# A change to a kernel

A Trainium2 kernel in raw Bass. Each change is traced through the code before it is run; then its result is given, and at the end why.

## The inputs

From the reference program:

~~~python
kernel_name = 'mk_gnn_resnorm_d1_gnn_r8_99b27d'
_drawn_inputs = setup_inputs
def setup_inputs(seed: int=0):
    np.random.seed(seed)
    _w = jnp.asarray
    def _rec_inputs():
        import jax
        import jax.numpy as jnp
        _gk = jax.random.key(seed)
        x = -0.0003713 + 1 * jax.random.normal(jax.random.fold_in(_gk, 1), (6250, 128), jnp.float32)
        _s = jax.random.randint(jax.random.fold_in(_gk, 2), (100000,), 0, 6250, jnp.int32)
        _d = jax.random.randint(jax.random.fold_in(_gk, 3), (100000,), 0, 6250, jnp.int32)
        _loop = jnp.arange(6250, dtype=jnp.int32)
        src = jnp.concatenate([_s, _d, _loop])
        dst = jnp.concatenate([_d, _s, _loop])
        _o = jnp.argsort(dst, stable=True)
        src = src[_o]
        dst = dst[_o]
        edge_attr_128 = 5.93493e-05 + 1.00006 * jax.random.normal(jax.random.fold_in(_gk, 11), (206250, 128), jnp.float32)
        return (x, src, dst, edge_attr_128)
    x, src, dst, edge_attr_128 = _rec_inputs()
    def _L0_gnn_setup():
        import jax, jax.numpy as jnp
        import numpy as np
        N_NODES = 12500
        N_EDGES = 75000
        HIDDEN = 128
        key = jax.random.key(seed)
        ks = jax.random.split(key, 12)
        s = 0.05
        x = jax.random.normal(ks[0], (N_NODES, HIDDEN), dtype=jnp.float32)
        edge_index = jax.random.randint(ks[1], (2, N_EDGES), 0, N_NODES, dtype=jnp.int64)
        edge_features = jax.random.normal(ks[2], (N_EDGES, HIDDEN), dtype=jnp.float32)
        global_feat = jax.random.normal(ks[3], (1, HIDDEN), dtype=jnp.float32)
        W_c = jax.random.normal(ks[4], (3 * HIDDEN, HIDDEN), dtype=jnp.float32) * s
        b_c = jnp.zeros((HIDDEN,), dtype=jnp.float32)
        W1 = jax.random.normal(ks[5], (HIDDEN, HIDDEN), dtype=jnp.float32) * s
        b1 = jnp.zeros((HIDDEN,), dtype=jnp.float32)
        W2 = jax.random.normal(ks[6], (HIDDEN, HIDDEN), dtype=jnp.float32) * s
        b2 = jnp.zeros((HIDDEN,), dtype=jnp.float32)
        W3 = jax.random.normal(ks[7], (HIDDEN, HIDDEN), dtype=jnp.float32) * s
        b3 = jnp.zeros((HIDDEN,), dtype=jnp.float32)
        return {'x': x, 'edge_index': edge_index, 'edge_features': edge_features, 'global_feat': global_feat, 'W_c': W_c, 'b_c': b_c, 'W1': W1, 'b1': b1, 'W2': W2, 'b2': b2, 'W3': W3, 'b3': b3}
    _L0_gnn_all = _L0_gnn_setup()
    _L0_gnn_in = {k: v for k, v in _L0_gnn_all.items() if k in ('global_feat', 'W_c', 'b_c', 'W1', 'b1', 'W2', 'b2', 'W3', 'b3')}
    del _L0_gnn_all
    return {'x': x, 'src': src, 'dst': dst, 'edge_attr_128': edge_attr_128, 'L0_gnn_global_feat': _L0_gnn_in['global_feat'], 'L0_gnn_W_c': _L0_gnn_in['W_c'], 'L0_gnn_b_c': _L0_gnn_in['b_c'], 'L0_gnn_W1': _L0_gnn_in['W1'], 'L0_gnn_b1': _L0_gnn_in['b1'], 'L0_gnn_W2': _L0_gnn_in['W2'], 'L0_gnn_b2': _L0_gnn_in['b2'], 'L0_gnn_W3': _L0_gnn_in['W3'], 'L0_gnn_b3': _L0_gnn_in['b3']}
def setup_inputs(seed=0):
    import zlib
    import numpy as np
    out = dict(_drawn_inputs(seed))
    spreads = {'L0_gnn_b_c': (0.0, 0.8),
     'L0_gnn_b1': (0.0, 0.8),
     'L0_gnn_b2': (0.0, 0.303),
     'L0_gnn_b3': (0.0, 0.1)}
    factors = {}
    for name, (base, spread) in spreads.items():
        noise = np.random.default_rng([zlib.crc32(name.encode()), seed]).standard_normal(out[name].shape)
        drawn = base * np.exp(spread * noise) if base else spread * noise
        out[name] = jnp.asarray(drawn.astype(out[name].dtype))
    for name, factor in factors.items():
        out[name] = (out[name] * factor).astype(out[name].dtype)
    return out
~~~

## The kernel

This version passes the check below.

~~~python
import concourse.bass as bass
from concourse import mybir
from contextlib import ExitStack
def gnn_edge_sum_mlp_layernorm(nc, x, xT, src, feats, glob, W_c, b_c, W1, b1, W2, b2, W3, b3, out):
    fp32, bf16, i32 = mybir.dt.float32, mybir.dt.bfloat16, mybir.dt.int32
    ALU = mybir.AluOpType
    ACT = mybir.ActivationFunctionType
    P = 128
    N, D = x.shape
    E = src.shape[0]
    COLS = E // P
    REST = E - COLS * P
    TILES = COLS + 1
    QUAD = 4
    GROUP = 8
    QG = GROUP // QUAD
    SLOTS = 4
    BODIES = TILES // (SLOTS * GROUP)
    LEFT = TILES - BODIES * SLOTS * GROUP
    TAIL = [min(GROUP, LEFT - t) // QUAD for t in range(0, LEFT, GROUP)]
    PADDED = (BODIES * SLOTS + len(TAIL)) * GROUP
    TABLES = 4
    ORDER = [0, 0, 0, 0, 1, 0, 1, 0, 1, 2, 0, 1, 2, 0, 1, 2, 3, 1, 2, 3, 1, 2, 3, 2, 3, 1, 3, 2, 3, 2, 3, 3]
    NP_ = 125
    NT = N // NP_
    ROWS = P * NT
    assert NP_ * NT == N and ROWS >= N + P and LEFT % QUAD == 0 and QG == 2 and len(TAIL) == 2
    assert len(ORDER) == SLOTS * GROUP and all(ORDER.count(k) == len(ORDER) // TABLES for k in range(TABLES))
    EPS = 1e-5
    feats_v = feats[0:COLS * P, :].rearrange("(p t) f -> p (t f)", t=COLS)
    src_v = src[0:COLS * P].rearrange("(p t) -> p t", t=COLS)
    tables = [nc.dram_tensor(f"node_table{k}", (ROWS, D), fp32, kind="Internal").ap() for k in range(TABLES)]
    tables_v = [t.rearrange("(p t) f -> p (t f)", t=NT) for t in tables]
    out_v = out.rearrange("(p t) f -> p (t f)", t=NT)
    ctx = ExitStack()
    with ctx:
        def sb(name, shape, dt=fp32):
            return ctx.enter_context(nc.sbuf_tensor(name, shape, dt))
        def sem(name):
            return ctx.enter_context(nc.semaphore(name))
        ids_i = sb("ids_i", [P, PADDED], i32)
        code_i = sb("code_i", [P, PADDED], mybir.dt.uint16)
        code16 = code_i[:, :].bitcast(mybir.dt.float16)
        code_f = sb("code_f", [P, PADDED])
        to_spare = sb("to_spare", [P, PADDED])
        code_now = sb("code_now", [P, SLOTS, GROUP], mybir.dt.float16)
        feat = sb("feat", [P, SLOTS, GROUP * D])
        parts = sb("parts", [P, 2, 3, GROUP * D], bf16)
        rest = sb("rest", [P, 2, GROUP * D])
        same = sb("same", [P, 2, QUAD * P], bf16)
        rows = sb("rows", [P, SLOTS, GROUP * D])
        moved = sb("moved", [P, SLOTS, GROUP])
        index = sb("index", [P, SLOTS, GROUP], i32)
        zeros = sb("zeros", [P, 10 * D])
        ident = sb("ident", [P, P])
        ident16 = sb("ident16", [P, P], mybir.dt.float16)
        spare_i = sb("spare_i", [P, 1], i32)
        spare_f = sb("spare_f", [P, 1])
        power_i = sb("power_i", [P, 1], i32)
        power = power_i[:, :].bitcast(fp32)
        power16 = sb("power16", [P, 1], bf16)
        limit = sb("limit", [P, 1])
        wc = sb("wc", [P, 3, D])
        w1 = sb("w1", [P, D])
        w2 = sb("w2", [P, D])
        w3 = sb("w3", [P, D])
        wcT = sb("wcT", [P, 2, D])
        wxa = sb("wxa", [P, 2, D])
        col_glob = sb("col_glob", [P, 1])
        col_bc = sb("col_bc", [P, 1])
        col_b1 = sb("col_b1", [P, 1])
        col_b2 = sb("col_b2", [P, 1])
        const_c = sb("const_c", [P, 1])
        const_1 = sb("const_1", [P, 1])
        b3row = sb("b3row", [1, D])
        b3all = sb("b3all", [P, D])
        ones = sb("ones", [1, P])
        eps = sb("eps", [P, 1])
        xn = sb("xn", [NP_, NT * D])
        xt = sb("xt", [P, NT * NP_])
        CH = 4
        chunks = [(c, min(CH, NT - c)) for c in range(0, NT, CH)]
        NCH = len(chunks)
        aggT = sb("aggT", [P, 2, CH * NP_])
        act_a = sb("act_a", [P, 2, 2, CH * NP_])
        act_z = sb("act_z", [P, 2, 2, CH * NP_])
        act_h = sb("act_h", [P, 2, 2, CH * NP_])
        stats = sb("stats", [P, 2, CH, 6])
        mv = sb("mv", [P, 2, CH, 2])
        var = sb("var", [P, 2, CH])
        logv = sb("logv", [P, 2, CH])
        guess = sb("guess", [P, 2, CH])
        newt = sb("newt", [P, 2, 3, CH])
        TSLOTS = 4
        assert 2 * TABLES * CH * D == SLOTS * GROUP * D and 4 * CH * D == 2 * GROUP * D
        tab = [buf[:, 2 * h:2 * h + 2, :].rearrange("p a (k n) -> p (a k) n", k=2)
               for buf in (rows, feat) for h in range(2)]
        half = rest[:, :, :].rearrange("p s (h n) -> p s h n", h=2)
        ps = ctx.enter_context(nc.psum_tensor("ps", [P, 8, 512], fp32))
        SPREAD, SUMS, COUNTS = 0, 2, 4
        TURN, LIN1, LIN2, LIN3 = 0, 2, 4, 6
        zeros_set = sem("zeros_set")
        ones_set = sem("ones_set")
        pads_set = sem("pads_set")
        consts_a = sem("consts_a")
        consts_set = sem("consts_set")
        spare_set = sem("spare_set")
        ident_cast = sem("ident_cast")
        ids_loaded = sem("ids_loaded")
        codes_made = sem("codes_made")
        codes_read = sem("codes_read")
        codes_staged = sem("codes_staged")
        spare_made = sem("spare_made")
        top_ready = sem("top_ready")
        rest_ready = sem("rest_ready")
        mid_ready = sem("mid_ready")
        low_ready = sem("low_ready")
        rest_zeroed = sem("rest_zeroed")
        ids_spread = sem("ids_spread")
        same_ready = sem("same_ready")
        summed = sem("summed")
        rows_ready = sem("rows_ready")
        moved_ready = sem("moved_ready")
        index_ready = sem("index_ready")
        weights_loaded = sem("weights_loaded")
        x_loaded = sem("x_loaded")
        turned_w = sem("turned_w")
        turned_w_copied = sem("turned_w_copied")
        const_c_done = sem("const_c_done")
        const_c_ready = sem("const_c_ready")
        folded = sem("folded")
        folded_ready = sem("folded_ready")
        const_1_done = sem("const_1_done")
        const_1_ready = sem("const_1_ready")
        b3_spread = sem("b3_spread")
        b3_ready = sem("b3_ready")
        xb_ready = sem("xb_ready")
        half_a = sem("half_a")
        half_b = sem("half_b")
        turned = sem("turned")
        aggT_ready = sem("aggT_ready")
        lin3_done = sem("lin3_done")
        resid_done = sem("resid_done")
        stats_done = sem("stats_done")
        aggr_done = sem("aggr_done")
        var_ready = sem("var_ready")
        logv_done = sem("logv_done")
        guess_ready = sem("guess_ready")
        newt_a = sem("newt_a")
        newt_b = sem("newt_b")
        newt_c = sem("newt_c")
        rstd_ready = sem("rstd_ready")
        normed = sem("normed")
        out_sent = sem("out_sent")
        feats_loaded = [sem(f"feats_loaded{s}") for s in range(SLOTS)]
        tables_zeroed = [sem(f"table_zeroed{k}") for k in range(TABLES)]
        table_settled = [sem(f"table_settled{k}") for k in range(TABLES)]
        tab_loaded = [sem(f"tab_loaded{s}") for s in range(TSLOTS)]
        lin_done = [sem(f"lin{n}_done") for n in (1, 2)]
        abs_done = [sem(f"abs{n}_done") for n in (1, 2)]
        exp_done = [sem(f"exp{n}_done") for n in (1, 2)]
        log_done = [sem(f"log{n}_done") for n in (1, 2)]
        hidden = [sem(f"hidden{n}_ready") for n in (1, 2)]
        def wait(eng, s, value):
            if not isinstance(value, int) or value > 0:
                eng.wait_ge(s, value)
        def over_groups(eng, do):
            for i in range(2):
                for s in range(SLOTS):
                    do(i, s, QG)
            with eng.Fori(2, BODIES) as i:
                for s in range(SLOTS):
                    do(i, s, QG)
            for s, quads in enumerate(TAIL):
                do(BODIES, s, quads)
        def groups(i, s, per=1):
            return i * (SLOTS * per) + s * per
        def is_last(i, s):
            return isinstance(i, int) and (i, s) == (BODIES, len(TAIL) - 1)
        def scatters(k, i, t):
            if isinstance(i, int) and i == 0:
                return ORDER[:t].count(k)
            return i * (SLOTS * GROUP // TABLES) + (t + TABLES - 1 - k) // TABLES
        def scattered_before(eng, i, s):
            if isinstance(i, int) and i == 0:
                return
            for k in range(TABLES):
                if isinstance(i, int) and i == 1:
                    wait(eng, table_settled[k], ORDER[:(s + 1) * GROUP].count(k) * 16)
                else:
                    eng.wait_ge(table_settled[k], groups(i, s + 1 - SLOTS, GROUP // TABLES * 16))
        block = ctx.enter_context(nc.Block())
        @block.sync
        def _(sp):
            sp.dma_start(ids_i[:, 0:COLS], src_v).then_inc(ids_loaded, 16)
            sp.wait_ge(pads_set, 1)
            sp.dma_start(ids_i[0:REST, COLS:TILES], src[COLS * P:E].rearrange("(p t) -> p t", t=1))\
              .then_inc(ids_loaded, 16)
            def load(i, s):
                sp.dma_start(feat[:, s, :], feats_v[:, bass.ds(groups(i, s, GROUP * D), GROUP * D)])\
                  .then_inc(feats_loaded[s], 16)
            load(0, 0)
            sp.wait_ge(zeros_set, 1)
            for k in range(TABLES):
                for j in range(0, NT, 10):
                    sp.dma_start(tables_v[k][:, j * D:(j + 10) * D], zeros[:, :])\
                      .then_inc(tables_zeroed[k], 16)
                if k + 1 < SLOTS:
                    load(0, k + 1)
            with sp.Fori(1, BODIES) as i:
                for s in range(SLOTS):
                    sp.wait_ge(rest_ready, groups(i, s + 1 - SLOTS))
                    load(i, s)
            for s, quads in enumerate(TAIL):
                sp.wait_ge(rest_ready, groups(BODIES, s + 1 - SLOTS))
                if not is_last(BODIES, s):
                    load(BODIES, s)
            n = (TAIL[-1] * QUAD - 1) * D
            at = groups(BODIES, s, GROUP * D)
            sp.dma_start(feat[:, s, 0:n], feats_v[:, at:at + n]).then_inc(feats_loaded[s], 16)
            sp.wait_ge(rest_zeroed, 1)
            sp.dma_start(feat[0:REST, s, n:n + D], feats[COLS * P:E, :]).then_inc(feats_loaded[s], 16)
            sp.dma_start(xn[:, :], x.rearrange("(p t) f -> p (t f)", t=NT)).then_inc(x_loaded, 16)
            sp.dma_start(xt[:, :], xT).then_inc(x_loaded, 16)
            for k in range(TABLES):
                sp.wait_ge(table_settled[k], TILES // TABLES * 16)
            def store(c):
                t0, nt = chunks[c]
                sp.wait_ge(normed, c + 1)
                for a, b in ((0, 112), (112, NP_)):
                    sp.dma_start(out_v[a:b, t0 * D:(t0 + nt) * D], xn[a:b, t0 * D:(t0 + nt) * D])\
                      .then_inc(out_sent, 16)
            for c, (t0, nt) in enumerate(chunks):
                wait(sp, half_a, c + 1 - TSLOTS)
                wait(sp, half_b, c + 1 - TSLOTS)
                for k in range(TABLES):
                    sp.dma_start(tab[c % TSLOTS][:, k, 0:nt * D], tables_v[k][:, t0 * D:(t0 + nt) * D])\
                      .then_inc(tab_loaded[c % TSLOTS], 16)
                if c >= 6:
                    store(c - 6)
            for c in range(NCH - 6, NCH):
                store(c)
            sp.wait_ge(out_sent, 32 * NCH)
        @block.gpsimd
        def _(pool):
            pool.iota(ids_i[:, COLS:PADDED], [[0, PADDED - COLS]], base=N, channel_multiplier=1)\
                .then_inc(pads_set, 1)
            pool.iota(spare_i[:, :], [[0, 1]], base=N, channel_multiplier=1).then_inc(consts_a, 1)
            pool.iota(power_i[:, :], [[0, 1]], base=(127 + 60) << 23, channel_multiplier=-(1 << 23))\
                .then_inc(consts_a, 1)
            pool.memset(ident[:, :], 0.0).then_inc(consts_a, 1)
            pool.wait_ge(consts_a, 3)
            pool.affine_select(out=ident[:, :], in_=ident[:, :], compare_op=ALU.not_equal, fill=1.0, base=0,
                               pattern=[[-1, P]], channel_multiplier=1).then_inc(consts_set, 1)
            def scatter(i, s, quads):
                pool.wait_ge(index_ready, groups(i, s + 1))
                for q in range(quads):
                    pool.wait_ge(rows_ready, groups(i, s, QG) + (q + 1))
                    for t in range(q * QUAD, (q + 1) * QUAD):
                        n = s * GROUP + t
                        first = isinstance(i, int) and i == 0
                        k = ORDER[n] if first else n % TABLES
                        if first and ORDER.index(k) == n:
                            pool.wait_ge(tables_zeroed[k], 16 * (NT // 10))
                        wait(pool, table_settled[k], scatters(k, i, n) * 16)
                        if not isinstance(i, int):
                            pool.nop(nofuse=True)
                        pool.indirect_dma_start(
                            tables[k], bass.IndirectOffsetOnAxis(ap=index[:, s, t:t + 1], axis=0),
                            rows[:, s, t * D:(t + 1) * D], None, compute_op=ALU.add)\
                            .then_inc(table_settled[k], 16)
            over_groups(pool, scatter)
            for c, (t0, nt) in enumerate(chunks):
                pool.wait_ge(tab_loaded[c % TSLOTS], 16 * TABLES * (c // TSLOTS + 1))
                wait(pool, turned, c - 1)
                pool.tensor_tensor(half[:, c % 2, 1, 0:nt * D], tab[c % TSLOTS][:, 2, 0:nt * D],
                                   tab[c % TSLOTS][:, 3, 0:nt * D], ALU.add).then_inc(half_b, 1)
        @block.vector
        def _(dve):
            dve.memset(zeros[:, :], 0.0).then_inc(zeros_set, 1)
            dve.memset(ones[:, :], 1.0).then_inc(ones_set, 1)
            dve.memset(eps[:, :], EPS).then_inc(ones_set, 1)
            dve.wait_ge(consts_a, 3)
            dve.tensor_copy(spare_f[:, :], spare_i[:, :]).then_inc(spare_set, 1)
            dve.tensor_scalar(limit[:, :], power, 2.5, None, ALU.mult).then_inc(spare_set, 1)
            dve.wait_ge(consts_set, 1)
            dve.tensor_copy(ident16[:, :], ident[:, :]).then_inc(ident_cast, 1)
            dve.tensor_copy(power16[:, :], power).then_inc(ident_cast, 1)
            dve.wait_ge(ids_loaded, 32)
            dve.tensor_scalar(code_i[:, :], ids_i[:, :], 1024.0, None, ALU.add).then_inc(codes_made, 1)
            def stage(i, s):
                dve.tensor_copy(code_now[:, s % SLOTS, :], code16[:, bass.ds(groups(i, s, GROUP), GROUP)])\
                   .then_inc(codes_staged, 1)
            dve.wait_ge(codes_made, 1)
            stage(0, 0)
            stage(0, 1)
            dve.tensor_copy(code_f[:, :], code16).then_inc(codes_read, 1)
            dve.wait_ge(spare_set, 2)
            dve.tensor_scalar(to_spare[:, :], ids_i[:, :], -1.0, spare_f[:, :], ALU.mult, ALU.add)\
               .then_inc(spare_made, 1)
            dve.wait_ge(codes_read, 1)
            dve.wait_ge(spare_made, 1)
            def split_rest(i, s, n):
                dve.wait_ge(top_ready, groups(i, s + 1))
                dve.tensor_tensor(rest[:, s % 2, 0:n], feat[:, s % SLOTS, 0:n], parts[:, s % 2, 0, 0:n],
                                  ALU.subtract).then_inc(rest_ready, 1)
            def split_low(i, s, n):
                dve.wait_ge(mid_ready, groups(i, s + 1))
                dve.tensor_tensor(parts[:, s % 2, 2, 0:n], rest[:, s % 2, 0:n], parts[:, s % 2, 1, 0:n],
                                  ALU.subtract).then_inc(low_ready, 1)
            def compare(i, s, q):
                dve.wait_ge(ids_spread, groups(i, s, QG) + (q + 1))
                dve.tensor_tensor(
                    same[:, q, :].rearrange("p (t e) -> p t e", t=QUAD),
                    ps[:, SPREAD + q, :].rearrange("p (t e) -> p t e", t=QUAD),
                    code_f[:, bass.ds(groups(i, s, GROUP) + q * QUAD, QUAD)].unsqueeze(2).to_broadcast([P, QUAD, P]),
                    ALU.is_equal).then_inc(same_ready, 1)
            def number(i, s, quads):
                n = quads * QUAD
                at = bass.ds(groups(i, s, GROUP), n)
                dve.wait_ge(summed, groups(i, s, QG) + quads)
                dve.scalar_tensor_tensor(moved[:, s, 0:n], ps[:, COUNTS, s * GROUP:s * GROUP + n], limit[:, :],
                                         to_spare[:, at], ALU.is_ge, ALU.mult).then_inc(moved_ready, 1)
                scattered_before(dve, i, s)
                dve.wait_ge(moved_ready, groups(i, s + 1))
                dve.tensor_tensor(index[:, s, 0:n], moved[:, s, 0:n], ids_i[:, at], ALU.add)\
                   .then_inc(index_ready, 1)
            def mark(i, s, quads):
                tail = isinstance(i, int) and i == BODIES
                n = (TAIL[s + 1] * QUAD if tail and s + 1 < len(TAIL) else GROUP) * D
                if tail and s == 0:
                    end = TAIL[-1] * QUAD * D
                    dve.memset(feat[:, len(TAIL) - 1, end - D:end], 0.0).then_inc(rest_zeroed, 1)
                compare(i, s, 0)
                if not tail:
                    stage(i, s + 2)
                if not is_last(i, s):
                    split_rest(i, s + 1, n)
                if quads > 1:
                    compare(i, s, 1)
                if not is_last(i, s):
                    split_low(i, s + 1, n)
                number(i, s, quads)
            split_rest(0, 0, GROUP * D)
            split_low(0, 0, GROUP * D)
            over_groups(dve, mark)
            dve.wait_ge(x_loaded, 32)
            dve.wait_ge(b3_ready, 1)
            x3 = xn[:, :].rearrange("p (t f) -> p t f", f=D)
            dve.tensor_tensor(x3, x3, b3all[0:NP_, :].unsqueeze(1).to_broadcast([NP_, NT, D]), ALU.add)\
               .then_inc(xb_ready, 1)
            def add_tables(c):
                nt = chunks[c][1]
                dve.wait_ge(tab_loaded[c % TSLOTS], 16 * TABLES * (c // TSLOTS + 1))
                wait(dve, turned, c - 1)
                dve.tensor_tensor(half[:, c % 2, 0, 0:nt * D], tab[c % TSLOTS][:, 0, 0:nt * D],
                                  tab[c % TSLOTS][:, 1, 0:nt * D], ALU.add).then_inc(half_a, 1)
            def softplus(layer, c):
                n = chunks[c][1] * NP_
                dve.wait_ge(log_done[layer], c + 1)
                dve.scalar_tensor_tensor(act_h[:, layer, c % 2, 0:n], act_z[:, layer, c % 2, 0:n], 0.0,
                                         act_a[:, layer, c % 2, 0:n], ALU.max, ALU.add).then_inc(hidden[layer], 1)
            def residual(c):
                t0, nt = chunks[c]
                part = xn[:, t0 * D:(t0 + nt) * D]
                dve.wait_ge(lin3_done, c + 1)
                if c == 0:
                    dve.wait_ge(xb_ready, 1)
                dve.tensor_tensor(part, part, ps[0:NP_, LIN3 + c % 2, 0:nt * D], ALU.add).then_inc(resid_done, 1)
            def statistics(c):
                t0, nt = chunks[c]
                dve.wait_ge(resid_done, c + 1)
                for t in range(nt):
                    dve.bn_stats(stats[0:NP_, c % 2, t, :], xn[:, (t0 + t) * D:(t0 + t + 1) * D])\
                       .then_inc(stats_done, 1)
                for t in range(nt):
                    dve.wait_ge(stats_done, t0 + t + 1)
                    dve.bn_aggr(mv[0:NP_, c % 2, t, :], stats[0:NP_, c % 2, t, :]).then_inc(aggr_done, 1)
                dve.wait_ge(aggr_done, t0 + nt)
                dve.tensor_scalar(var[0:NP_, c % 2, 0:nt], mv[0:NP_, c % 2, 0:nt, 1], EPS, None, ALU.add)\
                   .then_inc(var_ready, 1)
            def normalise(c):
                t0, nt = chunks[c]
                s = c % 2
                r0, v = guess[0:NP_, s, 0:nt], var[0:NP_, s, 0:nt]
                sq, br, r = (newt[0:NP_, s, j, 0:nt] for j in range(3))
                dve.wait_ge(guess_ready, c + 1)
                dve.tensor_tensor(sq, r0, r0, ALU.mult).then_inc(newt_a, 1)
                dve.wait_ge(newt_a, c + 1)
                dve.tensor_tensor(br, sq, v, ALU.mult).then_inc(newt_b, 1)
                dve.wait_ge(newt_b, c + 1)
                dve.tensor_scalar(sq, br, -0.5, 1.5, ALU.mult, ALU.add).then_inc(newt_c, 1)
                dve.wait_ge(newt_c, c + 1)
                dve.tensor_tensor(r, sq, r0, ALU.mult).then_inc(rstd_ready, 1)
                dve.wait_ge(rstd_ready, c + 1)
                for t in range(nt):
                    part = xn[:, (t0 + t) * D:(t0 + t + 1) * D]
                    last = dve.tensor_scalar(part, part, mv[0:NP_, s, t, 0:1], newt[0:NP_, s, 2, t:t + 1],
                                             ALU.subtract, ALU.mult)
                last.then_inc(normed, 1)
            for step in range(-1, NCH + 4):
                for lag, part in ((-1, add_tables), (3, residual), (1, lambda c: softplus(0, c)), (3, statistics),
                                  (2, lambda c: softplus(1, c)), (4, normalise)):
                    if 0 <= step - lag < NCH:
                        part(step - lag)
        @block.scalar
        def _(act):
            act.preload_act_table_set("natural_log_exp_and_others")
            act.dma_start(wc[:, :, :], W_c.rearrange("(c k) m -> k c m", c=3)).then_inc(weights_loaded, 16)
            for w_sb, w in ((w1, W1), (w2, W2), (w3, W3)):
                act.dma_start(w_sb[:, :], w).then_inc(weights_loaded, 16)
            for c_sb, v in ((col_glob, glob.rearrange("a k -> (a k)")), (col_bc, b_c), (col_b1, b1), (col_b2, b2)):
                act.dma_start(c_sb[:, :], v.rearrange("(k a) -> k a", a=1)).then_inc(weights_loaded, 16)
            act.dma_start(b3row[:, :], b3.rearrange("(a k) -> a k", a=1)).then_inc(weights_loaded, 16)
            def split_top(i, s, n):
                act.wait_ge(feats_loaded[s % SLOTS], (i + s // SLOTS) * 16 + (32 if is_last(i, s) else 16))
                wait(act, summed, groups(i, s - 1, QG))
                act.activation(parts[:, s % 2, 0, 0:n], feat[:, s % SLOTS, 0:n], ACT.Copy).then_inc(top_ready, 1)
            def split_mid(i, s, n):
                act.wait_ge(rest_ready, groups(i, s + 1))
                act.activation(parts[:, s % 2, 1, 0:n], rest[:, s % 2, 0:n], ACT.Copy).then_inc(mid_ready, 1)
            def copy_rows(i, s, q):
                act.wait_ge(summed, groups(i, s, QG) + (q + 1))
                act.activation(rows[:, s, q * QUAD * D:(q + 1) * QUAD * D], ps[:, SUMS + q, :],
                               ACT.Copy).then_inc(rows_ready, 1)
            def move(i, s, quads):
                tail = isinstance(i, int) and i == BODIES
                n = (TAIL[s + 1] * QUAD if tail and s + 1 < len(TAIL) else GROUP) * D
                if not is_last(i, s):
                    split_top(i, s + 1, n)
                scattered_before(act, i, s)
                copy_rows(i, s, 0)
                if not is_last(i, s):
                    split_mid(i, s + 1, n)
                if quads > 1:
                    copy_rows(i, s, 1)
            split_top(0, 0, GROUP * D)
            split_mid(0, 0, GROUP * D)
            over_groups(act, move)
            act.wait_ge(turned_w, 1)
            act.activation(wcT[:, :, :], ps[:, 5, 0:2 * D], ACT.Copy).then_inc(turned_w_copied, 1)
            act.wait_ge(const_c_done, 1)
            act.activation(const_c[:, :], ps[:, 6, 0:1], ACT.Identity, bias=col_bc[:, :]).then_inc(const_c_ready, 1)
            act.wait_ge(b3_spread, 1)
            act.activation(b3all[:, :], ps[:, 7, 0:D], ACT.Copy).then_inc(b3_ready, 1)
            act.wait_ge(folded, 1)
            act.activation(wxa[:, :, :], ps[:, 5, 2 * D:4 * D], ACT.Copy).then_inc(folded_ready, 1)
            act.wait_ge(const_1_done, 1)
            act.activation(const_1[:, :], ps[:, 6, 1:2], ACT.Identity, bias=col_b1[:, :]).then_inc(const_1_ready, 1)
            act.wait_ge(const_1_ready, 1)
            def copy_sums(c):
                n = chunks[c][1] * NP_
                act.wait_ge(turned, c + 1)
                wait(act, lin_done[0], c - 1)
                act.activation(aggT[:, c % 2, 0:n], ps[:, TURN + c % 2, 0:n], ACT.Copy).then_inc(aggT_ready, 1)
            def log1p_exp(layer, c):
                n = chunks[c][1] * NP_
                a = act_a[:, layer, c % 2, 0:n]
                act.wait_ge(lin_done[layer], c + 1)
                wait(act, hidden[layer], c - 1)
                z = ps[:, (LIN1, LIN2)[layer] + c % 2, 0:n]
                bias = (const_1, col_b2)[layer]
                act.activation(act_z[:, layer, c % 2, 0:n], z, ACT.Identity, bias=bias[:, :])
                act.activation(a, z, ACT.Abs, bias=bias[:, :]).then_inc(abs_done[layer], 1)
                act.wait_ge(abs_done[layer], c + 1)
                act.activation(a, a, ACT.Exp, scale=-1.0).then_inc(exp_done[layer], 1)
                act.wait_ge(exp_done[layer], c + 1)
                act.activation(a, a, ACT.Ln, bias=1.0).then_inc(log_done[layer], 1)
            def guess_rstd(c):
                nt = chunks[c][1]
                act.wait_ge(var_ready, c + 1)
                act.activation(logv[0:NP_, c % 2, 0:nt], var[0:NP_, c % 2, 0:nt], ACT.Ln).then_inc(logv_done, 1)
                act.wait_ge(logv_done, c + 1)
                wait(act, normed, c - 1)
                act.activation(guess[0:NP_, c % 2, 0:nt], logv[0:NP_, c % 2, 0:nt], ACT.Exp, scale=-0.5)\
                   .then_inc(guess_ready, 1)
            for step in range(NCH + 4):
                if step < NCH:
                    copy_sums(step)
                if 0 <= step - 1 < NCH:
                    log1p_exp(0, step - 1)
                if 0 <= step - 2 < NCH:
                    log1p_exp(1, step - 2)
                if 0 <= step - 4 < NCH:
                    guess_rstd(step - 4)
        @block.tensor
        def _(pe):
            def spread(i, s, q):
                if q == 0:
                    pe.wait_ge(codes_staged, groups(i, s + 1))
                for t in range(QUAD):
                    mm = pe.matmul(ps[:, SPREAD + q, t * P:(t + 1) * P],
                                   code_now[:, s % SLOTS, q * QUAD + t:q * QUAD + t + 1].to_broadcast([P, P]),
                                   ident16[:, :], start=True, stop=True)
                mm.then_inc(ids_spread, 1)
            def sum_group(i, s, quads):
                pe.wait_ge(low_ready, groups(i, s + 1))
                for q in range(quads):
                    pe.wait_ge(same_ready, groups(i, s, QG) + (q + 1))
                    wait(pe, rows_ready, groups(i, s - 1, QG) + (q + 1))
                    for t in range(QUAD):
                        j = q * QUAD + t
                        matrix = same[:, q, t * P:(t + 1) * P]
                        for part in range(3):
                            pe.matmul(ps[:, SUMS + q, t * D:(t + 1) * D], matrix,
                                      parts[:, s % 2, part, j * D:(j + 1) * D], start=(part == 0), stop=(part == 2))
                        mm = pe.matmul(ps[:, COUNTS, s * GROUP + j:s * GROUP + j + 1], matrix, power16[:, :],
                                       start=True, stop=True)
                    mm.then_inc(summed, 1)
                    if not is_last(i, s) and not (isinstance(i, int) and i == BODIES and q >= TAIL[s + 1]):
                        spread(i, s + 1, q)
            pe.wait_ge(ident_cast, 2)
            for q in range(QG):
                spread(0, 0, q)
            over_groups(pe, sum_group)
            pe.wait_ge(weights_loaded, 16 * 9)
            pe.wait_ge(ones_set, 2)
            for part in range(2):
                mm = pe.matmul(ps[:, 5, part * D:(part + 1) * D], wc[:, part, :], ident[:, :], start=True, stop=True)
            mm.then_inc(turned_w, 1)
            pe.matmul(ps[:, 6, 0:1], wc[:, 2, :], col_glob[:, :], start=True, stop=True).then_inc(const_c_done, 1)
            pe.matmul(ps[:, 7, 0:D], ones[:, :], b3row[:, :], start=True, stop=True).then_inc(b3_spread, 1)
            pe.wait_ge(turned_w_copied, 1)
            for part in range(2):
                mm = pe.matmul(ps[:, 5, (2 + part) * D:(3 + part) * D], wcT[:, part, :], w1[:, :],
                               start=True, stop=True)
            mm.then_inc(folded, 1)
            pe.wait_ge(const_c_ready, 1)
            pe.matmul(ps[:, 6, 1:2], w1[:, :], const_c[:, :], start=True, stop=True).then_inc(const_1_done, 1)
            def turn(c):
                pe.wait_ge(half_a, c + 1)
                pe.wait_ge(half_b, c + 1)
                wait(pe, aggT_ready, c - 1)
                for t in range(chunks[c][1]):
                    for h in range(2):
                        mm = pe.matmul(ps[:, TURN + c % 2, t * NP_:(t + 1) * NP_],
                                       half[0:NP_, c % 2, h, t * D:(t + 1) * D], ident[0:NP_, 0:NP_],
                                       start=(h == 0), stop=(h == 1))
                mm.then_inc(turned, 1)
            def linear1(c):
                t0, nt = chunks[c]
                out1 = ps[:, LIN1 + c % 2, 0:nt * NP_]
                if c == 0:
                    pe.wait_ge(folded_ready, 1)
                    pe.wait_ge(const_1_ready, 1)
                    pe.wait_ge(x_loaded, 32)
                wait(pe, abs_done[0], c - 1)
                pe.matmul(out1, wxa[:, 0, :], xt[:, t0 * NP_:(t0 + nt) * NP_], start=True, stop=False)
                pe.wait_ge(aggT_ready, c + 1)
                pe.matmul(out1, wxa[:, 1, :], aggT[:, c % 2, 0:nt * NP_], start=False, stop=True)\
                  .then_inc(lin_done[0], 1)
            def linear2(c):
                n = chunks[c][1] * NP_
                pe.wait_ge(hidden[0], c + 1)
                wait(pe, abs_done[1], c - 1)
                pe.matmul(ps[:, LIN2 + c % 2, 0:n], w2[:, :], act_h[:, 0, c % 2, 0:n], start=True, stop=True)\
                  .then_inc(lin_done[1], 1)
            def linear3(c):
                pe.wait_ge(hidden[1], c + 1)
                wait(pe, resid_done, c - 1)
                for t in range(chunks[c][1]):
                    mm = pe.matmul(ps[0:NP_, LIN3 + c % 2, t * D:(t + 1) * D],
                                   act_h[:, 1, c % 2, t * NP_:(t + 1) * NP_], w3[:, :], start=True, stop=True)
                mm.then_inc(lin3_done, 1)
            for step in range(NCH + 3):
                for lag, part in enumerate((turn, linear1, linear2, linear3)):
                    if 0 <= step - lag < NCH:
                        part(step - lag)
def kernel(**inputs):
    import numpy as np
    import concourse.bacc as bacc
    from concourse import mybir as mb
    from concourse.bass_utils import run_bass_kernel_spmd
    nc = bacc.Bacc("TRN2", target_bir_lowering=False, num_devices=1)
    given = {
        "x": inputs["x"],
        "xT": np.asarray(inputs["x"]).reshape(125, 50, 128).transpose(2, 1, 0).reshape(128, 6250),
        "src": inputs["src"], "feats": inputs["edge_attr_128"],
        "glob": inputs["L0_gnn_global_feat"], "W_c": inputs["L0_gnn_W_c"], "b_c": inputs["L0_gnn_b_c"],
        "W1": inputs["L0_gnn_W1"], "b1": inputs["L0_gnn_b1"], "W2": inputs["L0_gnn_W2"],
        "b2": inputs["L0_gnn_b2"], "W3": inputs["L0_gnn_W3"], "b3": inputs["L0_gnn_b3"],
    }
    arrays, args = {}, []
    for name, a in given.items():
        a = np.ascontiguousarray(a)
        arrays[f"in_{name}"] = a
        args.append(nc.dram_tensor(f"in_{name}", a.shape, mb.dt.from_np(a.dtype), kind="ExternalInput").ap())
    args.append(nc.dram_tensor("out_rows", (6250, 128), mb.dt.float32, kind="ExternalOutput").ap())
    gnn_edge_sum_mlp_layernorm(nc, *args)
    r = run_bass_kernel_spmd(nc, [arrays], core_ids=[0])
    return r.results[0]["out_rows"]
~~~

## The check

Each version is built for the chip and then run in the instruction-level simulator with its race detector on. The run must end, and the outputs must be finite and agree with the reference within bounds. A version can fail by a data race, a semaphore race, a deadlock, NaN or inf, wrong values, a read of memory that it has not written, or a refusal by the build. The simulator fills memory that was never written with NaN and refuses most reads of bytes that still belong to an earlier tile.

## Change 1, to the kernel above

~~~diff
--- before.py
+++ after.py
@@ -31,6 +31,7 @@
     src_v = src[0:COLS * P].rearrange("(p t) -> p t", t=COLS)
     tables = [nc.dram_tensor(f"node_table{k}", (ROWS, D), fp32, kind="Internal").ap() for k in range(TABLES)]
     tables_v = [t.rearrange("(p t) f -> p (t f)", t=NT) for t in tables]
+    x_v = x.rearrange("(p t) f -> p (t f)", t=NT)
     out_v = out.rearrange("(p t) f -> p (t f)", t=NT)
     ctx = ExitStack()
     with ctx:
@@ -135,8 +136,8 @@
         b3_spread = sem("b3_spread")
         b3_ready = sem("b3_ready")
         xb_ready = sem("xb_ready")
-        half_a = sem("half_a")
-        half_b = sem("half_b")
+        half_ready = sem("half_ready")
+        shift_ready = sem("shift_ready")
         turned = sem("turned")
         aggT_ready = sem("aggT_ready")
         lin3_done = sem("lin3_done")
@@ -199,15 +200,25 @@
             def load(i, s):
                 sp.dma_start(feat[:, s, :], feats_v[:, bass.ds(groups(i, s, GROUP * D), GROUP * D)])\
                   .then_inc(feats_loaded[s], 16)
+            def load_x(t):
+                sp.dma_start(xn[:, bass.ds(t * D, D)], x_v[:, bass.ds(t * D, D)]).then_inc(x_loaded, 16)
+                sp.dma_start(xt[:, bass.ds(t * NP_, NP_)], xT[:, bass.ds(t * NP_, NP_)]).then_inc(x_loaded, 16)
             load(0, 0)
+            load(0, 1)
             sp.wait_ge(zeros_set, 1)
-            for k in range(TABLES):
-                for j in range(0, NT, 10):
-                    sp.dma_start(tables_v[k][:, j * D:(j + 10) * D], zeros[:, :])\
-                      .then_inc(tables_zeroed[k], 16)
-                if k + 1 < SLOTS:
-                    load(0, k + 1)
+            ZC = 10
+            writes = [(k, j) for k in range(TABLES) for j in range(0, NT, ZC)]
+            for n, (k, j) in enumerate(writes):
+                if n >= 2:
+                    k2, j2 = writes[n - 2]
+                    sp.wait_ge(tables_zeroed[k2], (j2 // ZC + 1) * 16)
+                sp.dma_start(tables_v[k][:, j * D:(j + ZC) * D], zeros[:, :]).then_inc(tables_zeroed[k], 16)
+                if (k, j) in ((0, 0), (0, 2 * ZC)):
+                    load(0, 2 if j == 0 else 3)
+            load_x(0)
+            assert BODIES == NT
             with sp.Fori(1, BODIES) as i:
+                load_x(i)
                 for s in range(SLOTS):
                     sp.wait_ge(rest_ready, groups(i, s + 1 - SLOTS))
                     load(i, s)
@@ -220,19 +231,16 @@
             sp.dma_start(feat[:, s, 0:n], feats_v[:, at:at + n]).then_inc(feats_loaded[s], 16)
             sp.wait_ge(rest_zeroed, 1)
             sp.dma_start(feat[0:REST, s, n:n + D], feats[COLS * P:E, :]).then_inc(feats_loaded[s], 16)
-            sp.dma_start(xn[:, :], x.rearrange("(p t) f -> p (t f)", t=NT)).then_inc(x_loaded, 16)
-            sp.dma_start(xt[:, :], xT).then_inc(x_loaded, 16)
             for k in range(TABLES):
                 sp.wait_ge(table_settled[k], TILES // TABLES * 16)
             def store(c):
                 t0, nt = chunks[c]
-                sp.wait_ge(normed, c + 1)
+                sp.wait_ge(normed, t0 + nt)
                 for a, b in ((0, 112), (112, NP_)):
                     sp.dma_start(out_v[a:b, t0 * D:(t0 + nt) * D], xn[a:b, t0 * D:(t0 + nt) * D])\
                       .then_inc(out_sent, 16)
             for c, (t0, nt) in enumerate(chunks):
-                wait(sp, half_a, c + 1 - TSLOTS)
-                wait(sp, half_b, c + 1 - TSLOTS)
+                wait(sp, half_ready, 2 * (c + 1 - TSLOTS))
                 for k in range(TABLES):
                     sp.dma_start(tab[c % TSLOTS][:, k, 0:nt * D], tables_v[k][:, t0 * D:(t0 + nt) * D])\
                       .then_inc(tab_loaded[c % TSLOTS], 16)
@@ -270,11 +278,25 @@
                             rows[:, s, t * D:(t + 1) * D], None, compute_op=ALU.add)\
                             .then_inc(table_settled[k], 16)
             over_groups(pool, scatter)
-            for c, (t0, nt) in enumerate(chunks):
+            def add_tables(c):
+                nt = chunks[c][1]
                 pool.wait_ge(tab_loaded[c % TSLOTS], 16 * TABLES * (c // TSLOTS + 1))
                 wait(pool, turned, c - 1)
-                pool.tensor_tensor(half[:, c % 2, 1, 0:nt * D], tab[c % TSLOTS][:, 2, 0:nt * D],
-                                   tab[c % TSLOTS][:, 3, 0:nt * D], ALU.add).then_inc(half_b, 1)
+                for h in range(2):
+                    pool.tensor_tensor(half[:, c % 2, h, 0:nt * D], tab[c % TSLOTS][:, 2 * h, 0:nt * D],
+                                       tab[c % TSLOTS][:, 2 * h + 1, 0:nt * D], ALU.add).then_inc(half_ready, 1)
+            def normalise(c):
+                t0, nt = chunks[c]
+                pool.wait_ge(shift_ready, c + 1)
+                for t in range(nt):
+                    part = xn[:, (t0 + t) * D:(t0 + t + 1) * D]
+                    pool.tensor_scalar(part, part, newt[0:NP_, c % 2, 2, t:t + 1], newt[0:NP_, c % 2, 1, t:t + 1],
+                                       ALU.mult, ALU.add).then_inc(normed, 1)
+            for step in range(NCH + 4):
+                if step < NCH:
+                    add_tables(step)
+                if step >= 4:
+                    normalise(step - 4)
         @block.vector
         def _(dve):
             dve.memset(zeros[:, :], 0.0).then_inc(zeros_set, 1)
@@ -344,17 +366,16 @@
             split_rest(0, 0, GROUP * D)
             split_low(0, 0, GROUP * D)
             over_groups(dve, mark)
-            dve.wait_ge(x_loaded, 32)
+            dve.wait_ge(x_loaded, 32 * NT)
             dve.wait_ge(b3_ready, 1)
             x3 = xn[:, :].rearrange("p (t f) -> p t f", f=D)
             dve.tensor_tensor(x3, x3, b3all[0:NP_, :].unsqueeze(1).to_broadcast([NP_, NT, D]), ALU.add)\
                .then_inc(xb_ready, 1)
-            def add_tables(c):
-                nt = chunks[c][1]
-                dve.wait_ge(tab_loaded[c % TSLOTS], 16 * TABLES * (c // TSLOTS + 1))
-                wait(dve, turned, c - 1)
-                dve.tensor_tensor(half[:, c % 2, 0, 0:nt * D], tab[c % TSLOTS][:, 0, 0:nt * D],
-                                  tab[c % TSLOTS][:, 1, 0:nt * D], ALU.add).then_inc(half_a, 1)
+            def copy_sums(c):
+                n = chunks[c][1] * NP_
+                dve.wait_ge(turned, c + 1)
+                wait(dve, lin_done[0], c - 1)
+                dve.tensor_copy(aggT[:, c % 2, 0:n], ps[:, TURN + c % 2, 0:n]).then_inc(aggT_ready, 1)
             def softplus(layer, c):
                 n = chunks[c][1] * NP_
                 dve.wait_ge(log_done[layer], c + 1)
@@ -379,12 +400,14 @@
                 dve.wait_ge(aggr_done, t0 + nt)
                 dve.tensor_scalar(var[0:NP_, c % 2, 0:nt], mv[0:NP_, c % 2, 0:nt, 1], EPS, None, ALU.add)\
                    .then_inc(var_ready, 1)
-            def normalise(c):
+            def rstd(c):
                 t0, nt = chunks[c]
                 s = c % 2
                 r0, v = guess[0:NP_, s, 0:nt], var[0:NP_, s, 0:nt]
                 sq, br, r = (newt[0:NP_, s, j, 0:nt] for j in range(3))
                 dve.wait_ge(guess_ready, c + 1)
+                if c >= 2:
+                    dve.wait_ge(normed, sum(n for _, n in chunks[:c - 1]))
                 dve.tensor_tensor(sq, r0, r0, ALU.mult).then_inc(newt_a, 1)
                 dve.wait_ge(newt_a, c + 1)
                 dve.tensor_tensor(br, sq, v, ALU.mult).then_inc(newt_b, 1)
@@ -393,14 +416,11 @@
                 dve.wait_ge(newt_c, c + 1)
                 dve.tensor_tensor(r, sq, r0, ALU.mult).then_inc(rstd_ready, 1)
                 dve.wait_ge(rstd_ready, c + 1)
-                for t in range(nt):
-                    part = xn[:, (t0 + t) * D:(t0 + t + 1) * D]
-                    last = dve.tensor_scalar(part, part, mv[0:NP_, s, t, 0:1], newt[0:NP_, s, 2, t:t + 1],
-                                             ALU.subtract, ALU.mult)
-                last.then_inc(normed, 1)
-            for step in range(-1, NCH + 4):
-                for lag, part in ((-1, add_tables), (3, residual), (1, lambda c: softplus(0, c)), (3, statistics),
-                                  (2, lambda c: softplus(1, c)), (4, normalise)):
+                dve.scalar_tensor_tensor(br, mv[0:NP_, s, 0:nt, 0], -1.0, r, ALU.mult, ALU.mult)\
+                   .then_inc(shift_ready, 1)
+            for step in range(NCH + 4):
+                for lag, part in ((0, copy_sums), (3, residual), (1, lambda c: softplus(0, c)), (3, statistics),
+                                  (2, lambda c: softplus(1, c)), (4, rstd)):
                     if 0 <= step - lag < NCH:
                         part(step - lag)
         @block.scalar
@@ -448,11 +468,6 @@
             act.wait_ge(const_1_done, 1)
             act.activation(const_1[:, :], ps[:, 6, 1:2], ACT.Identity, bias=col_b1[:, :]).then_inc(const_1_ready, 1)
             act.wait_ge(const_1_ready, 1)
-            def copy_sums(c):
-                n = chunks[c][1] * NP_
-                act.wait_ge(turned, c + 1)
-                wait(act, lin_done[0], c - 1)
-                act.activation(aggT[:, c % 2, 0:n], ps[:, TURN + c % 2, 0:n], ACT.Copy).then_inc(aggT_ready, 1)
             def log1p_exp(layer, c):
                 n = chunks[c][1] * NP_
                 a = act_a[:, layer, c % 2, 0:n]
@@ -471,12 +486,10 @@
                 act.wait_ge(var_ready, c + 1)
                 act.activation(logv[0:NP_, c % 2, 0:nt], var[0:NP_, c % 2, 0:nt], ACT.Ln).then_inc(logv_done, 1)
                 act.wait_ge(logv_done, c + 1)
-                wait(act, normed, c - 1)
+                wait(act, shift_ready, c - 1)
                 act.activation(guess[0:NP_, c % 2, 0:nt], logv[0:NP_, c % 2, 0:nt], ACT.Exp, scale=-0.5)\
                    .then_inc(guess_ready, 1)
             for step in range(NCH + 4):
-                if step < NCH:
-                    copy_sums(step)
                 if 0 <= step - 1 < NCH:
                     log1p_exp(0, step - 1)
                 if 0 <= step - 2 < NCH:
@@ -528,8 +541,7 @@
             pe.wait_ge(const_c_ready, 1)
             pe.matmul(ps[:, 6, 1:2], w1[:, :], const_c[:, :], start=True, stop=True).then_inc(const_1_done, 1)
             def turn(c):
-                pe.wait_ge(half_a, c + 1)
-                pe.wait_ge(half_b, c + 1)
+                pe.wait_ge(half_ready, 2 * (c + 1))
                 wait(pe, aggT_ready, c - 1)
                 for t in range(chunks[c][1]):
                     for h in range(2):
@@ -543,7 +555,7 @@
                 if c == 0:
                     pe.wait_ge(folded_ready, 1)
                     pe.wait_ge(const_1_ready, 1)
-                    pe.wait_ge(x_loaded, 32)
+                    pe.wait_ge(x_loaded, 32 * NT)
                 wait(pe, abs_done[0], c - 1)
                 pe.matmul(out1, wxa[:, 0, :], xt[:, t0 * NP_:(t0 + nt) * NP_], start=True, stop=False)
                 pe.wait_ge(aggT_ready, c + 1)
~~~

### Trace

1. The hunks, in order.
 - `x_v` is a view of `x`. `half_a` and `half_b` become `half_ready`, and `shift_ready` is new.
 - SP: `load_x` fills `xn` and `xt` by slices. The zero writes are throttled through `tables_zeroed`. The first feature loads move.
 - SP tail: the whole-tensor x loads go. `store` waits `normed` by tile, and the `tab` reuse waits `half_ready`.
 - Pool: both table halves are added, and `normalise` works on `xn` with `newt`.
 - DVE: `add_tables` leaves and `copy_sums` arrives (banks 0 and 1 to `aggT`). `normalise` becomes `rstd` plus a shift in `newt` column 1.
 - ACT: `copy_sums` leaves, and `guess_rstd` waits `shift_ready`.
 - PE: `turn` waits `half_ready`, and `linear1` waits `x_loaded` at `32 * NT`.

2. Constants. E = 206250, so COLS = 1611, REST = 42 and TILES = 1612. BODIES = 50, LEFT = 12 and TAIL = [2, 1]. NT = 50, so `assert BODIES == NT` holds. There are 13 chunks: twelve of 4 tiles and one of 2.

3. Does `x_loaded` reach its wait? `load_x(0)` and `load_x(i)` for i = 1..49 make 50 calls of two DMAs, which is 100 * 16 = 1600. `32 * NT` is 1600. Both waits need every increment, so partial sums cannot meet them. Slice 49 of `xn` ends at column 6400 and slice 49 of `xt` ends at 6250, the tensor widths. Nothing else writes or reads these buffers before the two waits. Closed.

4. The zero writes. `writes` is (0,0), (0,10), (0,20), (0,30), (0,40), (1,0) and so on, 20 entries.
 - n = 0: a DMA on `tables_zeroed[0]`, no wait.
 - n = 1: a second DMA on `tables_zeroed[0]`, no wait.
 - n = 2: `k2, j2 = (0, 0)`, so `sp.wait_ge(tables_zeroed[0], 16)`. At that point DMAs 0 and 1 may both be in flight, each adding 16 to the same semaphore.
 - n = 3: the wait is for 32, and DMAs 1 and 2 may be in flight.
 - n = 5: the wait is for 64, for (0,30), while (0,40) may be in flight on the same semaphore.
 - n = 6: the wait is for 80, every increment of table 0, so it is sound.
 - n = 19: the wait is `tables_zeroed[3] >= 64` while (3,40) may be in flight.

5. Is 16 at n = 2 reached only by DMA 0? The Trainium skill (DMA: Bandwidth & Descriptors) says that completion is not FIFO per issuing engine. It also says that with two DMAs in flight on one semaphore a wait for the earlier one can be met by the later one's engine completions. Eight engines of each DMA make 16 with neither landed. Being on one SP queue does not help. This wait can be met by different increments.

6. Does the passing code contain the same form?
 - `feats_loaded[s]` has one load in flight per slot, because `rest_ready` reaches group 4(i-1)+s+1 before the reload. The tail pair is awaited at its full sum.
 - `tab_loaded` is awaited at all four tables, and the slot is reloaded only after use.
 - Each `table_settled[k]` scatter waits for its predecessor.
 - The old `tables_zeroed` was awaited only at 80, and `out_sent` only at its total.
 
 So the intermediate wait with two DMAs outstanding is new. It protects no data: the zero slices are disjoint, and Pool still waits for `16 * (NT // 10)` = 80 before a table's first scatter. The fault is in the semaphore, not in the values.

7. Table halves on Pool. `add_tables(c)` waits `tab_loaded[c % 4]` at 64 * (c // 4 + 1), then writes both halves, giving `half_ready` 2(c + 1). SP reloads slot c % 4 after `2 * (c - 3)`: at c = 4 that is 2, both reads of chunk 0. At c = 12 it is 18, which ends chunk 8. `turn(c)` waits 2(c + 1). Pool rewrites `half` after `turned >= c - 1`, so `turn(c-2)` has finished. The older readers of `rest` precede the last scatter, which precedes `tab_loaded`. Closed.

8. `copy_sums` on DVE. It waits `turned >= c + 1` and `lin_done[0] >= c - 1`, so the `aggT` slot of c - 2 is free. PE rewrites bank c % 2 only after `aggT_ready >= c - 1`. The last `compare` read of banks 0 and 1 precedes `same_ready`, `summed`, `index_ready`, the scatter and then `half_ready`. A PSUM read into SBUF is legal on VectorE. Closed.

9. The shift. `scalar_tensor_tensor(br, mean, -1.0, r, mult, mult)` gives -mean * r after the `rstd_ready` wait, and the earlier read of `br` has been awaited through `newt_c`. Pool computes x * r + shift, equal to (x - mean) * r. Its operands are fp32 in SBUF on 125 partitions, and its two `[P, 1]` scalars share a dtype. The in-place write follows `shift_ready`, hence `resid_done` and `stats_done`.

10. Reuse of `newt`, `mv` and `guess`. At c = 2, `rstd` waits `normed >= sum(chunks[:1])` = 4, all of chunk 0. At c = 12 it waits 44, chunks 0 to 10. `guess(c)` waits `shift_ready >= c - 1`, after the last read of `guess(c-2)`. The mean is read by DVE at step c + 2 for chunk c - 2, and DVE rewrites `mv` at step c + 3, on a strict FIFO, with awaited instructions between. Stores wait t0 + nt: 4 for chunk 0 and 50 for chunk 12. Closed.

11. Deadlock. At step c Pool adds tables c, then normalises c - 4. `normalise(c-4)` needs `rstd(c-4)` at DVE step c, whose `copy_sums(c)` needs `turn(c)`, fed by the add that Pool issued first. SP at c = 6 stores chunk 0, which Pool normalises at its step 4 with tables 0 to 4 already requested. At c = 12 the store is chunk 6, Pool step 10, whose loads were issued earlier. `linear1(c-1)` needs `copy_sums(c-1)`, one DVE step earlier. No cycle appears. Space does not grow.

12. Weighing. Data ordering, values and liveness close for the moved stages. What remains is `sp.wait_ge(tables_zeroed[k2], (j2 // ZC + 1) * 16)`, met at n = 2 near the kernel's start, with two unordered DMAs incrementing one semaphore. On the stated completion rules that is a semaphore race. The uncertainty is whether the detector treats two DMAs of one queue as ordered. The forecast is a semaphore race at the throttled zero writes.

Verdict before the run: it fails with a semaphore race (chance of passing: 32 in 100).

### Result

The version failed with a semaphore race.

~~~text
SemaphoreRace: SP (I-62) waits for semaphore $157 table_zeroed0 >= 16, which can be met by SP (I-58) (incremented it to 16) and also by SP (I-60) (incremented it to 32): on hardware the wait may pass after either.
~~~

## Trying a fix

Steps 4 to 6 found this fault: the message's SP wait I-62, `table_zeroed0 >= 16`, is the n = 2 wait, and I-58 and I-60 are likely writes 0 and 1. Alternating two semaphores gives each one outstanding write, keeps the throttle and finishes table 0 first.

~~~diff
--- before.py
+++ after.py
@@ -155,5 +155,5 @@
         out_sent = sem("out_sent")
         feats_loaded = [sem(f"feats_loaded{s}") for s in range(SLOTS)]
-        tables_zeroed = [sem(f"table_zeroed{k}") for k in range(TABLES)]
+        tables_zeroed = [sem(f"tables_zeroed{h}") for h in range(2)]
         table_settled = [sem(f"table_settled{k}") for k in range(TABLES)]
         tab_loaded = [sem(f"tab_loaded{s}") for s in range(TSLOTS)]
@@ -210,8 +210,6 @@
             writes = [(k, j) for k in range(TABLES) for j in range(0, NT, ZC)]
             for n, (k, j) in enumerate(writes):
-                if n >= 2:
-                    k2, j2 = writes[n - 2]
-                    sp.wait_ge(tables_zeroed[k2], (j2 // ZC + 1) * 16)
-                sp.dma_start(tables_v[k][:, j * D:(j + ZC) * D], zeros[:, :]).then_inc(tables_zeroed[k], 16)
+                wait(sp, tables_zeroed[n % 2], n // 2 * 16)
+                sp.dma_start(tables_v[k][:, j * D:(j + ZC) * D], zeros[:, :]).then_inc(tables_zeroed[n % 2], 16)
                 if (k, j) in ((0, 0), (0, 2 * ZC)):
                     load(0, 2 if j == 0 else 3)
@@ -270,5 +268,6 @@
                         k = ORDER[n] if first else n % TABLES
                         if first and ORDER.index(k) == n:
-                            pool.wait_ge(tables_zeroed[k], 16 * (NT // 10))
+                            for h in range(2):
+                                pool.wait_ge(tables_zeroed[h], 16 * ((NT // 10 * (k + 1) + 1 - h) // 2))
                         wait(pool, table_settled[k], scatters(k, i, n) * 16)
                         if not isinstance(i, int):
~~~

Write n waits for every earlier increment of its own semaphore, so none can stand in for another. Pool now waits for 48 and 32, 80 and 80, 128 and 112, 160 and 160 for tables 0 to 3. Later increments follow SP's wait for the counted ones, hence are safe. The new risk is these counts, which check by hand. A second fault in the moved late stages could still show, but their trace closes; a pass is likely. Chance of passing: 83 in 100.

The patched version passed the check.

The run confirms that the race on the zero writes is gone and that no further fault shows in the simulator; the patched version was not run on a chip. The patch cures the fault: at most two zero writes stay in flight, and nothing of the change is given up. Ordering `writes` by slice before table could also serve, but would finish table 0 only at n = 16. No run tested that.

## Why change 1 failed

The rule comes from the message and from the Trainium skill (DMA: Bandwidth & Descriptors): completion is not FIFO per issuing engine, and with two DMAs in flight on one semaphore, a wait that counts only the earlier one can be met by increments of the later one. The passing kernel had no throttle and waited only for the full 80.

On a chip the early wait would probably do no damage: the slices are disjoint, `zeros` is only read, and Pool still waits for 80. Only the throttle weakens. That follows from the code; not run on a chip.

The trace in hindsight. Steps 4 and 5 decided it, and step 6 set the new wait correctly against the old one at 80.

Step 4 is false at its end: "n = 19: the wait is `tables_zeroed[3] >= 64` while (3,40) may be in flight". `writes[17]` is (3,20), so the wait is for 48 and the other write in flight is (3,30); (3,40) is issued after that wait.

The result settles the doubt of step 12 for this wait: the detector does not order the increments of these two DMAs of one SP queue. The patched version keeps the moved stages unchanged, and its pass in the simulator agrees with steps 7 to 11.

To carry over. When a throttle is added to a run of DMAs, check at each intermediate wait how many DMAs on that semaphore may be in flight. Where one that the wait does not count may be in flight before the counted ones have landed, give each in-flight place its own semaphore, or otherwise order that DMA after them, even on one queue.
